# A change to a kernel

A Trainium2 kernel in raw Bass. Each change is traced through the code before it is run; then its result is given, and at the end why.

## The inputs

From the reference program:

~~~python
kernel_name = 'mk_conv_preact_d2_conv_nhwc768_r2_3e757d'
~~~

The reference program's inputs, by name, type and shape:

~~~text
x: float32 [4, 32, 32, 384]
L0_conv_in_proj_w: float32 [384, 384]
L0_conv_conv_w: float32 [192, 1, 3, 3]
L0_conv_conv_b: float32 [192]
L0_conv_x_proj_w: float32 [4, 56, 192]
L0_conv_dt_projs_w: float32 [4, 192, 24]
L0_conv_dt_projs_b: float32 [4, 192]
L0_conv_A_logs: float32 [768, 16]
L0_conv_Ds: float32 [768]
L0_conv_out_norm_g: float32 [192]
L0_conv_out_norm_b: float32 [192]
L0_conv_out_proj_w: float32 [384, 192]
L1_conv_router_w: float32 [4, 384]
L1_conv_router_b: float32 [4]
L1_conv_fc1_w: float32 [4, 96, 384]
L1_conv_fc1_b: float32 [4, 96]
L1_conv_fc2_w: float32 [4, 384, 96]
L1_conv_fc2_b: float32 [4, 384]
~~~

## The kernel

This version passes the check below. Parts that the changes do not touch are left out, as marked.

~~~python
from contextlib import ExitStack
import concourse.bass as bass
from concourse import mybir
F32 = mybir.dt.float32
BF16 = mybir.dt.bfloat16
ALU = mybir.AluOpType
ACT = mybir.ActivationFunctionType
AX_X = mybir.AxisListType.X
P = 128
BATCH = 4
HW = 32
L = HW * HW
C = 384
NC = C // P
GN_GROUPS = 32
DI = 192
HALF = DI - P
N = 16
R = 24
DIRS = 4
KIND = 3
PAIRS = BATCH // 2
TT = L // P
PAD = HW + 2
EXPERTS = 4
HID = 96
BANK = 512
PIECES = 3
PR = 32
KEPT = ("wout", "gam", "bet", "wr", "rb", "w1", "b1", "w2", "b2", "spread", "eyeb", "wdt", "apar", "dpar", "mask", "ones")
PROJ = 4
UNITS = 4 * BATCH
CG = 3
NP = N // 2
STEPS = NP * CG
BLK = 8
RING = 4
CROWS = 3
TRIPLES = 3
# ... lines 40 to 45 left out
def need(eng, semaphore, value):
    if isinstance(value, int) and value <= 0:
        return
    eng.wait_ge(semaphore, value)
# ... lines 50 to 52 left out
def halves():
    return [slice(q * BANK, (q + 1) * BANK) for q in range(L // BANK)]
def unit_of(u):
    return u // 4, u // 2 % 2, u % 2
def chunks_of(u):
# ... lines 58 to 82 stand in the diff
            return ctx.enter_context(nc.sbuf_tensor("h_" + name, shape, dt))
        def sem(name):
            return ctx.enter_context(nc.semaphore("h_" + name))
        eye, gavg = keep["eye"], keep["gavg"]
        win = sb("win", [P, NC, C])
        wx = sb("wx", [P, 4, P])
        conv_p = sb("conv_p", [P, KIND, 10])
        xin = [keep["area"][:, KIND * i:KIND * (i + 1)].rearrange("p a l -> p (a l)").rearrange("p (t c) -> p t c", c=C)
               for i in range(2)]
        xt = sb("xt", [P, 2, NC, L])
        xn = sb("xn", [P, 2, NC, L])
        xpad = sb("xpad", [P, KIND, PAD, PAD])
# ... lines 95 to 100 stand in the diff
        mv = sb("mv", [P, BATCH, NC, 2])
        gmean = sb("gmean", [P, BATCH, NC])
        dev = sb("dev", [P, BATCH, NC])
        chan_var = sb("chan_var", [P, BATCH, NC])
        rstd = sb("rstd", [P, BATCH, NC])
        std = sb("std", [P, BATCH, NC])
        eps = sb("eps", [P, 1])
        big = [ctx.enter_context(nc.psum_tensor(f"h_big{i}", [P, L], F32)) for i in range(2)]
        pz = [ctx.enter_context(nc.psum_tensor(f"h_pz{i}", [P, BANK], F32)) for i in range(2)]
        pst = ctx.enter_context(nc.psum_tensor("h_pst", [P, BANK], F32))
        weights_in = {name: sem(f"{name}_in") for name in ("eye", "gavg", "win", "conv_p", "wx")}
        x_in = [sem(f"x_in{b}") for b in range(BATCH)]
        xt_out = [sem(f"xt_out{b}") for b in range(BATCH)]
        borders = sem("borders")
        turned = sem("turned")
# ... lines 116 to 123 left out
        xpad_ready = sem("xpad_ready")
        z_done = sem("z_done")
        z_ready = sem("z_ready")
        z_out = sem("z_out")
        convolved = [sem(f"convolved{kind}") for kind in range(KIND)]
# ... lines 129 to 138 stand in the diff
        def use_t(b, c):
            return b * NC + c if b < 3 else b * NC + c + KIND
        def use_x(pair, kind):
            return 3 * NC + kind if pair == 0 else BATCH * NC + KIND + kind
        def use_p(pair, k):
            return BATCH * NC + PAIRS * KIND + xd(pair, k)
        emptied = {}
        for b in range(BATCH):
            for c in range(NC):
                emptied[use_t(b, c)] = (xt_ready, b * NC + c + 1)
        for pair in range(PAIRS):
# ... lines 150 to 154 left out
        def _(sp):
# ... lines 156 to 162 left out
            for b in range(BATCH):
                if b >= 2:
                    sp.wait_ge(turned, NC * (b - 1))
# ... lines 166 to 170 left out
            for b in range(BATCH):
                sp.wait_ge(xt_ready, NC * (b + 1))
                sp.dma_start(d["xt"][b].rearrange("c p l -> p c l"), xt[:, b % 2]).then_inc(xt_out[b], 16)
                if b == 1:
                    for name, src in keep_from.items():
                        sp.dma_start(keep[name][:], src).then_inc(shared["kept_in"], 16)
            for pair in range(PAIRS):
                if pair:
                    sp.wait_ge(turned, NC * BATCH)
                    sp.wait_ge(u_out, U_STORED)
# ... lines 181 to 192 stand in the diff
                    sp.dma_start(d["xd"][2 * pair + m, o], dbl[:, i % 2]).then_inc(xd_out[i % 2], 16)
            for b in range(BATCH):
# ... lines 195 to 200 stand in the diff
        def _(pe):
            pe.wait_ge(weights_in["eye"], 16)
            def big_for(use):
                if use >= 2:
                    pe.wait_ge(*emptied[use - 2])
                return big[use % 2]
            def transposes(b):
                pe.wait_ge(x_in[b], 16)
                for c in range(NC):
                    buf = big_for(use_t(b, c))
                    for t in range(TT):
                        mm = pe.transpose(buf[:, t * P:(t + 1) * P], xin[b % 2][:, t, c * P:(c + 1) * P], eye[:])
                    mm.then_inc(turned, 1)
            def averages(b, step):
# ... lines 215 to 222 left out
                else:
                    pe.wait_ge(var_stats, b + 1 if b < 2 else BATCH)
                for co in range(NC):
                    near = neighbours(co)
                    for ci in near:
                        rhs = mv[:, b, ci, 0:1] if step == 0 else chan_var[:, b, ci:ci + 1]
                        col = (b * 2 + step) * NC + co
                        mm = pe.matmul(pst[:, col:col + 1], gavg[:, ci * NC + co], rhs,
                                       start=(ci == near[0]), stop=(ci == near[-1]))
                mm.then_inc((mean_sums, var_sums)[step], 1)
            def in_proj_x(pair):
                pe.wait_ge(xn_ready, 2 * (pair + 1))
                pe.wait_ge(weights_in["win"], 16)
                for kind in range(KIND):
                    buf = big_for(use_x(pair, kind))
                    for q in halves():
                        if kind < 2:
                            for c in range(NC):
                                mm = pe.matmul(buf[:, q], win[:, c, 0:P], xn[:, kind, c, q], start=(c == 0), stop=(c == NC - 1))
                        else:
                            for b in range(2):
                                for c in range(NC):
                                    mm = pe.matmul(buf[b * HALF:(b + 1) * HALF, q], win[:, c, P:DI], xn[:, b, c, q],
                                                   start=(c == 0), stop=(c == NC - 1))
                    mm.then_inc(xh_done, 1)
            def in_proj_z(pair, tiles):
                for t in tiles:
                    i = pair * TT + t
                    need(pe, z_ready, i - 1)
                    for b in range(2):
                        for c in range(NC):
                            mm = pe.matmul(pz[i % 2][:, b * DI:(b + 1) * DI], xn[:, b, c, t * P:(t + 1) * P], win[:, c, DI:C],
                                           start=(c == 0), stop=(c == NC - 1))
                    mm.then_inc(z_done, 1)
            def x_proj(pair, tiles):
                for k in tiles:
                    o, b = k // 2, k % 2
                    src = xct if o else xc
                    pe.wait_ge(xct_ready if o else xc_ready, KIND * (pair + 1))
                    pe.wait_ge(weights_in["wx"], 16)
                    buf = big_for(use_p(pair, k))
                    rest_rows = slice(b * HALF, (b + 1) * HALF)
                    for q in halves():
                        pe.matmul(buf[:, q], wx[:, 2 * o], src[:, b, q], start=True, stop=False)
                        mm = pe.matmul(buf[:, q], wx[rest_rows, 2 * o + 1], src[rest_rows, 2, q], start=False, stop=True)
                    mm.then_inc(xd_done, 1)
# ... lines 269 to 291 left out
        def _(act):
            def copy_xt(b):
                for c in range(NC):
                    act.wait_ge(turned, b * NC + c + 1)
# ... lines 296 to 298 left out
                    nc.scalar.copy(xt[:, b % 2, c], big[use_t(b, c) % 2][:]).then_inc(xt_ready, 1)
            def root(b):
                act.wait_ge(var_sums, b + 1 if b < 2 else BATCH)
                nc.scalar.activation(std[:, b], pst[:, (b * 2 + 1) * NC:(b * 2 + 2) * NC], ACT.Sqrt,
                                     bias=eps[:]).then_inc(std_ready, 1)
            def fill_xpad(pair, kinds):
                act.wait_ge(borders, 1)
                for kind in kinds:
                    act.wait_ge(xh_done, pair * KIND + kind + 1)
                    need(act, convolved[kind], pair * 9)
                    nc.scalar.copy(xpad[:, kind, 1:HW + 1, 1:HW + 1],
                                   big[use_x(pair, kind) % 2][:].rearrange("p (h w) -> p h w", h=HW)).then_inc(xpad_ready, 1)
            def silu_z(pair, tiles):
                for t in tiles:
                    i = pair * TT + t
                    act.wait_ge(z_done, i + 1)
                    need(act, z_out, 16 * pair)
                    nc.scalar.activation(zt[:, t], pz[i % 2][:, 0:2 * DI], ACT.Silu).then_inc(z_ready, 1)
            def silu_conv(pair, kind):
# ... lines 318 to 331 stand in the diff
            root(1)
            copy_xt(2)
            fill_xpad(0, range(KIND))
            copy_xt(3)
# ... lines 336 to 357 left out
        def convolve(eng, pair, kind, taps=range(9)):
            eng.wait_ge(weights_in["conv_p"], 16)
            eng.wait_ge(xpad_ready, pair * KIND + kind + 1)
            need(eng, xc_ready, (KIND * (pair - 1) + kind + 1) if pair else 0)
            out = acc[:, kind].rearrange("p (h w) -> p h w", h=HW)
            for tap in taps:
                view = xpad[:, kind, tap // 3:tap // 3 + HW, tap % 3:tap % 3 + HW]
                w = conv_p[:, kind, tap:tap + 1]
                if tap == 0:
                    eng.tensor_scalar(out, view, w, None, ALU.mult).then_inc(convolved[kind], 1)
                else:
                    eng.wait_ge(convolved[kind], pair * 9 + tap)
                    eng.scalar_tensor_tensor(out, view, w, out, ALU.mult, ALU.add).then_inc(convolved[kind], 1)
        @block.vector
        def _(dve):
# ... lines 373 to 379 left out
            def channel_stats(b):
                for c in range(NC):
                    dve.wait_ge(xt_ready, b * NC + c + 1)
                    for h, q in enumerate(halves()):
                        last = nc.vector.bn_stats(st[:, c, h], xt[:, b % 2, c, q])
                    link(last)
                    last = nc.vector.bn_aggr(mv[:, b, c], st[:, c].rearrange("p a s -> p (a s)"))
                last.then_inc(chan_stats, 1)
# ... lines 388 to 394 left out
            def normalise(b):
# ... lines 396 to 398 left out
                for c in range(NC):
                    last = nc.vector.tensor_scalar(xn[:, b % 2, c], xt[:, b % 2, c], gmean[:, b, c:c + 1],
                                                   rstd[:, b, c:c + 1], ALU.subtract, ALU.mult)
                last.then_inc(xn_ready, 1)
# ... lines 403 to 420 left out
            convolve(dve, 1, 2)
        @block.gpsimd
        def _(pool):
            nc.gpsimd.memset(xpad[:], 0.0).then_inc(borders, 1)
# ... lines 425 to 434 stand in the diff
            return ctx.enter_context(nc.sbuf_tensor("s_" + name, shape, dt))
        def sem(name):
            return ctx.enter_context(nc.semaphore("s_" + name))
        eye, mask, rows, u01, u2, wdt = (keep[k] for k in ("eye", "mask", "rows", "u01", "u2", "wdt"))
        apar, dpar = keep["apar"], keep["dpar"]
        dd = keep["area"][:].rearrange("p a l -> p (a l)").rearrange("p (n k j) -> p n k j", n=N, k=BLK)
        amin = sb("amin", [P, UNITS // BATCH * STEPS])
        aneg = sb("aneg", [P, UNITS // BATCH * STEPS])
# ... lines 443 to 445 left out
        dt_of = zs.rearrange("p (k c) -> p k c", k=BLK)
        ut = sb("ut", [P, BLK, DI])
        dtut = sb("dtut", [P, 2, BLK, DI])
        bt = sb("bt", [P, 2, N, BLK])
        dup = sb("dup", [P, 2, CG, L])
        a = sb("a", [P, RING, L])
        h = sb("h", [P, TRIPLES * CG, L])
        crow = sb("crow", [P, CROWS, L])
        y01, y2 = ys["y01"], ys["y2"]
        pb = ctx.enter_context(nc.psum_tensor("s_pb", [P, 2, L], F32))
        py = ctx.enter_context(nc.psum_tensor("s_py", [P, L], F32))
        py2 = ctx.enter_context(nc.psum_tensor("s_py2", [P, BANK], F32))
# ... lines 458 to 463 stand in the diff
        aexp_ready = sem("aexp_ready")
        aneg_ready = sem("aneg_ready")
        dsum_ready = sem("dsum_ready")
        abs_ready = sem("abs_ready")
# ... lines 468 to 479 left out
        h_ready = sem("h_ready")
        hc_ready = sem("hc_ready")
        y_added = sem("y_added")
        y_taken = sem("y_taken")
        block = ctx.enter_context(nc.Block())
        LAST = UNITS * STEPS
        U_LOADED, ROWS_LOADED = 16 * 3, 16 * 2
# ... lines 487 to 493 stand in the diff
            rows_n = slice(4 * piece, 4 * piece + 4)
            shape = [P, 4 * BLK, HALF]
            tt(dd[:, rows_n].rearrange("p n k j -> p (n k) j"),
               bt[:, u % 2, rows_n].rearrange("p n k -> p (n k)").unsqueeze(2).broadcast_to(shape),
               mask[:].unsqueeze(1).broadcast_to(shape), ALU.mult).then_inc(built, 1)
        def round_cols(r):
            return slice(r * BANK, (r + 1) * BANK)
        def taken(b, o):
            return 2 * b + o
        @block.sync
        def _(sp):
# ... lines 505 to 513 stand in the diff
                sp.wait_ge(y_taken, 2 * (taken(b, o) + 1))
                part = slice(b % 2 * HALF, (b % 2 + 1) * HALF)
# ... lines 516 to 523 stand in the diff
                        sp.wait_ge(chunk_done, CHUNK[u, "BT", 0] + 1)
# ... lines 525 to 539 stand in the diff
            sp.wait_ge(chunk_done, len(CHUNK))
            sp.dma_start(ys["y0"][:], d["y"][0, 0].rearrange("t p l -> p t l")).then_inc(shared["y0_in"], 16)
            sp.dma_start(ys["y1"][:], d["y"][0, 1].rearrange("t p l -> p t l")).then_inc(shared["y1_in"], 16)
            store_y(BATCH - 1, 1)
        @block.tensor
        def _(pe):
            def chunk(u, what, i):
                b, o, s = unit_of(u)
                need(pe, chunk_taken, CHUNK[u, what, i])
                if what == "Z":
                    pe.wait_ge(rows_in, ROWS_LOADED * (u + 1))
                    for x in range(2):
                        mm = pe.matmul(pm[:, x * DI:(x + 1) * DI], tokens(rows[0:R + 1], 2 * i + x), wdt[:, o + 2 * s],
                                       start=True, stop=True)
                if what == "BT":
                    for blk in range(BLK):
# ... lines 556 to 576 stand in the diff
                step = u * STEPS + i
                if i == 0:
                    pe.wait_ge(dtu_ready, u + 1)
                if i % 6 == 0:
                    piece = i // 6
                    pe.wait_ge(d_pool if piece % 2 else d_act, 2 * u + piece // 2 + 1)
                need(pe, h_ready, step - 1)
                for blk in range(BLK):
                    for r in range(2):
                        here = slice(r * HALF, (r + 1) * HALF)
                        for par in range(2):
                            mm = pe.matmul(pb[par * HALF:(par + 1) * HALF, step % 2, r * BANK + blk:(r + 1) * BANK:BLK],
                                           dtut[here, u % 2, blk, g * HALF:(g + 1) * HALF], dd[here, 2 * n + par, blk],
                                           start=True, stop=True)
                mm.then_inc(b_row, 1)
            def add_y(n, part):
                b, o, s = unit_of(n // NP)
                first, last = n % (2 * NP) == 0, n % (2 * NP) == 2 * NP - 1
# ... lines 595 to 608 stand in the diff
                chunk(0, *what)
            for u in range(UNITS):
                for i in range(STEPS):
                    step = u * STEPS + i
                    spread_b(u, i)
                    if step >= LAG:
                        add_y((step - LAG) // CG, (step - LAG) % CG)
                    if u + 1 < UNITS:
                        for what in chunks_of(u + 1):
# ... lines 618 to 622 left out
        def _(act):
            def take_chunk(u, what, i):
                act.wait_ge(chunk_done, CHUNK[u, what, i] + 1)
                if what == "Z":
                    need(act, dtu_ready, u)
                    need(act, dt_ready, ROUNDS * u)
                    dst, src = zs[:, 2 * DI * i:2 * DI * (i + 1)], pm[:, 0:2 * DI]
                if what == "BT":
                    need(act, d_act, 2 * (u - 1))
                    need(act, d_pool, 2 * (u - 1))
                    dst = bt[:, u % 2].rearrange("p n k -> p k n")
                    src = pm[:, 0:BLK * N].rearrange("p (k n) -> p k n", k=BLK)
                if what == "UT":
# ... lines 636 to 643 stand in the diff
                    act.wait_ge(chunk_taken, CHUNK[u, "Z", 3] + 1)
                    nc.scalar.activation(ez, zs, ACT.Abs).then_inc(abs_ready, 1)
                if part == 1:
                    act.wait_ge(abs_ready, u + 1)
                    nc.scalar.activation(ez, ez, ACT.Exp, scale=-1.0).then_inc(exp_ready, 1)
                if part == 2:
                    act.wait_ge(exp_ready, u + 1)
                    nc.scalar.activation(wz, ez, ACT.Identity, bias=1.0).then_inc(w_ready, 1)
            def logarithm(u, r):
                act.wait_ge(exp_ready, u + 1)
                act.wait_ge(chunk_taken, CHUNK[u, "DUP", 0])
                need(act, dt_ready, ROUNDS * u + r)
                nc.scalar.activation(pm[:], ez[:, round_cols(r)], ACT.Ln, bias=1.0).then_inc(ln_ready, 1)
            def build_rows(u, piece, lo, hi):
                if lo == 0:
                    act.wait_ge(chunk_taken, CHUNK[u, "BT", 0] + 1)
                    need(act, b_row, STEPS * (u - 1) + 6 * (piece + 1) if u else 0)
                for at in range(lo, min(hi, 4 * BLK)):
                    n, blk = 4 * piece + at // BLK, at % BLK
                    row = nc.scalar.activation(dd[:, n, blk], mask[:], ACT.Identity, scale=bt[:, u % 2, n, blk:blk + 1])
                if hi >= 4 * BLK:
                    row.then_inc(d_act, 1)
            def share(k):
                return 4 * BLK * k // 12
            def decay(step):
                u, i = step // STEPS, step % STEPS
# ... lines 670 to 676 stand in the diff
            def take_y(b):
                act.wait_ge(y_added, CG * NP * 4 * (b + 1))
                act.wait_ge(y_stored[b // 2], Y_STORED // 4 * (2 * (b % 2) + 1))
                nc.scalar.copy(y01[:], py[:]).then_inc(y_taken, 1)
                nc.scalar.copy(y2[:], py2[:]).then_inc(y_taken, 1)
# ... lines 682 to 723 left out
        def _(dve):
            def softplus(u, r, part):
                at = round_cols(r)
                count = ROUNDS * u + r + 1
                if part == 0:
                    dve.wait_ge(w_ready, u + 1)
                    dve.wait_ge(ln_ready, count)
                    nc.vector.scalar_tensor_tensor(pm[:], wz[:, at], -1.0, pm[:], ALU.add, ALU.subtract).then_inc(short_ready, 1)
                if part == 1:
                    dve.wait_ge(short_ready, count)
                    nc.vector.tensor_tensor(pm[:], ez[:, at], pm[:], ALU.subtract).then_inc(log_ready, 1)
                if part == 2:
                    dve.wait_ge(log_ready, count)
                    nc.vector.scalar_tensor_tensor(pm[:], ez[:, at], LN2, pm[:], ALU.mult, ALU.max).then_inc(floor_ready, 1)
                if part == 3:
                    dve.wait_ge(floor_ready, count)
                    nc.vector.scalar_tensor_tensor(zs[:, at], zs[:, at], 0.0, pm[:], ALU.max, ALU.add).then_inc(dt_ready, 1)
            def times_u(u):
                dve.wait_ge(dt_ready, ROUNDS * (u + 1))
                dve.wait_ge(chunk_taken, CHUNK[u - u % 2, "UT", 3] + 1)
                need(dve, b_row, STEPS * (u - 1))
                nc.vector.tensor_tensor(dtut[:, u % 2].rearrange("p k c -> p (k c)"), zs, ut[:].rearrange("p k c -> p (k c)"),
                                        ALU.mult).then_inc(dtu_ready, 1)
            def take_y(b):
                dve.wait_ge(y_added, CG * NP * (4 * b + 2))
                dve.wait_ge(u_in, U_LOADED * (u_load(b, "skip") + 1))
                if b:
                    dve.wait_ge(y_stored[(b - 1) // 2], Y_STORED // 4 * (2 * ((b - 1) % 2) + 2))
# ... lines 752 to 761 stand in the diff
            dve.wait_ge(shared["kept_in"], 16 * len(KEPT))
            nc.vector.tensor_scalar(amin[:], apar[:], LOG_MAX, None, ALU.min).then_inc(amin_ready, 1)
            nc.vector.tensor_reduce(dsum[:], dpar[:], AX_X, ALU.add).then_inc(dsum_ready, 1)
            dve.wait_ge(dsum_ready, 1)
            for r in range(ROUNDS):
                for part in range(4):
                    softplus(0, r, part)
            times_u(0)
            for u in range(UNITS):
                b, o, s = unit_of(u)
                for i in range(STEPS):
                    step_h(u * STEPS + i)
                    if i == 6 and s == 0 and o == 1:
                        take_y(b)
                    if u + 1 < UNITS:
                        if 9 <= i < 15:
                            softplus(u + 1, (i - 9) // 2, (i - 9) % 2 * 2)
                            softplus(u + 1, (i - 9) // 2, (i - 9) % 2 * 2 + 1)
                        if i == 15:
                            times_u(u + 1)
# ... lines 782 to 802 stand in the diff
        eng.wait_ge(shared["y0_in"], 16 * (pair + 1))
        eng.wait_ge(shared["y1_in"], 16 * (pair + 1))
        whole = ys["y0"][:, kind].rearrange("p (h w) -> p h w", h=HW)
        tt(whole, whole, ys["y1"][:, kind].rearrange("p (w h) -> p h w", w=HW), ALU.add).then_inc(shared["sum_ready"], 1)
def tail(nc, d, keep, ys, shared):
    with ExitStack() as ctx:
        def sb(name, shape, dt=F32):
            return ctx.enter_context(nc.sbuf_tensor("t_" + name, shape, dt))
        def sem(name):
            return ctx.enter_context(nc.semaphore("t_" + name))
        eye, gavg, wout, gam, bet, wr, rb, w1, b1, w2, b2, spread, eyeb = (
# ... lines 814 to 848 left out
        big = [ctx.enter_context(nc.psum_tensor(f"t_big{i}", [P, L], F32)) for i in range(2)]
        small = [ctx.enter_context(nc.psum_tensor(f"t_small{i}", [P, BANK], F32)) for i in range(3)]
        stat = ctx.enter_context(nc.psum_tensor("t_stat", [P, BANK], F32))
        y0_in, y1_in, sum_ready = shared["y0_in"], shared["y1_in"], shared["sum_ready"]
        sz_in = sem("sz_in")
        xt_in = [sem(f"xt_in{b}") for b in range(BATCH)]
# ... lines 855 to 865 left out
        sums = sem("sums")
# ... lines 867 to 893 left out
        order = [("YT", 0, t) for t in range(TT)] + [("BK", 0, k) for k in range(KIND)]
# ... lines 895 to 911 left out
        def _(sp):
            sp.dma_start(sz[:].rearrange("p t b c -> p t (b c)"), d["sz"][0]).then_inc(sz_in, 16)
            sp.dma_start(xt[0], d["xt"][0].rearrange("c p l -> p c l")).then_inc(xt_in[0], 16)
            sp.wait_ge(shared["y_stored"][1], Y_STORED)
# ... lines 916 to 921 left out
            for b in range(BATCH):
                for t in range(TT):
                    i = b * TT + t
                    sp.wait_ge(small_taken, little.index(("F2", b, t)) + 1)
# ... lines 926 to 929 left out
            for i in range(4):
                sp.wait_ge(out_stored[i], 16 * BATCH * TT // 4)
        @block.tensor
        def _(pe):
            def y_to_tokens(pair, t):
                if t == 0:
                    pe.wait_ge(sum_ready, KIND * (pair + 1))
                for kind in range(KIND):
                    mm = pe.transpose(small_of("YT", pair, t)[:, kind * P:(kind + 1) * P], y0[:, kind, t * P:(t + 1) * P], eye[:])
                mm.then_inc(yt_done, 1)
            def gated_back(pair, kind):
                for t in range(TT):
                    if kind == 0:
                        pe.wait_ge(gate_ready, pair * TT + t + 1)
                    mm = pe.transpose(big_of("BK", pair, kind)[:, t * P:(t + 1) * P], gated[:, t, kind], eye[:])
                mm.then_inc(back_done, 1)
            def out_proj(b, c):
                pair, o = b // 2, b % 2
                r = slice(o * HALF, (o + 1) * HALF)
                pe.wait_ge(yg_ready, KIND * (pair + 1))
                for q in halves():
                    buf = big_of("OP", b, c)[:, q]
                    pe.matmul(buf, wout[:, 0, c * P:(c + 1) * P], yg[:, o, q], start=True, stop=False)
                    mm = pe.matmul(buf, wout[r, 1, c * P:(c + 1) * P], yg[r, 2, q], start=False, stop=True)
                mm.then_inc(op_done, 1)
            def average(b, step):
                pe.wait_ge(stats, 2 * b + step + 1)
                need(pe, lg_ready, b)
                for co in range(NC):
                    near = neighbours(co)
                    for ci in near:
                        rhs = mv[:, ci, 0:1] if step == 0 else chan_var[:, ci:ci + 1]
                        col = step * NC + co
                        mm = pe.matmul(stat[:, col:col + 1], gavg[:, ci * NC + co], rhs,
                                       start=(ci == near[0]), stop=(ci == near[-1]))
                mm.then_inc(sums, 1)
            def logits(b):
                pe.wait_ge(xn_ready, b + 1)
                for t in range(TT):
                    for c in range(NC):
                        mm = pe.matmul(stat[:, 64 + t * EXPERTS:64 + (t + 1) * EXPERTS], xn[:, b % 2, c, t * P:(t + 1) * P], wr[:, c],
                                       start=(c == 0), stop=(c == NC - 1))
                mm.then_inc(lg_done, 1)
            def first_layer(b, j):
                for q in halves():
                    for c in range(NC):
                        mm = pe.matmul(big_of("F1", b, j)[:, q], w1[:, c, j * P:(j + 1) * P], xn[:, b % 2, c, q],
# ... lines 977 to 1075 left out
        def _(pool):
            def gate(pair):
                pool.wait_ge(sz_in, 16 * (pair + 1))
                need(pool, back_done, KIND * pair)
                for t in range(TT):
                    pool.wait_ge(yln, pair * TT + t + 1)
                    nc.gpsimd.tensor_tensor(gated[:, t, 0:2], yt[:, t, :, 0:P], sz[:, t, :, 0:P], ALU.mult)
                    nc.gpsimd.tensor_tensor(gated[:, t, 2].rearrange("p (b c) -> p b c", b=2), yt[:, t, :, P:DI], sz[:, t, :, P:DI],
                                            ALU.mult).then_inc(gate_ready, 1)
# ... lines 1085 to 1088 left out
        def _(dve):
# ... lines 1090 to 1095 left out
            V = nc.vector
            def ln_stats(pair):
                for t in range(TT):
                    dve.wait_ge(small_taken, little.index(("YT", pair, t)) + 1)
                    for b in range(2):
                        last = V.bn_stats(ln_st[:, t, b], yt[:, t, b])
                link(last)
                for t in range(TT):
                    for b in range(2):
                        last = V.bn_aggr(ln_mv[:, t, b], ln_st[:, t, b])
                last.then_inc(ln_stat, 1)
            def ln_apply(pair):
                dve.wait_ge(ln_stat, pair + 1)
                for part in range(2):
                    tiles = range(part * TT // 2, (part + 1) * TT // 2)
                    for t in tiles:
                        for b in range(2):
                            last = V.scalar_tensor_tensor(yt[:, t, b], yt[:, t, b], ln_mv[:, t, b, 0:1], gam[:], ALU.subtract, ALU.mult)
# ... lines 1114 to 1117 left out
                    for t in tiles:
                        for b in range(2):
                            last = V.scalar_tensor_tensor(yt[:, t, b], yt[:, t, b], ln_r[:, t, b:b + 1], bet[:], ALU.mult, ALU.add)
                        last.then_inc(yln, 1)
            def residual(b, c):
# ... lines 1123 to 1127 left out
                for h, q in enumerate(halves()):
                    last = V.bn_stats(st[:, c, h], x1[:, b % 2, c, q])
                link(last)
                last = V.bn_aggr(mv[:, c], st[:, c].rearrange("p a s -> p (a s)"))
                if c == NC - 1:
                    last.then_inc(stats, 1)
# ... lines 1134 to 1140 left out
            def normalise(b):
# ... lines 1142 to 1144 left out
                for c in range(NC):
                    last = V.tensor_scalar(xn[:, b % 2, c], x1[:, b % 2, c], gmean[:, c:c + 1], rstd[:, c:c + 1], ALU.subtract, ALU.mult)
                last.then_inc(xn_ready, 1)
# ... lines 1148 to 1180 left out
            def weigh(b, j):
                dve.wait_ge(gelu_ready, NC * b + j + 1)
                dve.wait_ge(sp_done, NC * b + j + 1)
                V.tensor_tensor(hid[:, j], hid[:, j], big_of("SP", b, j)[:], ALU.mult).then_inc(hw_ready, 1)
            def split_b2():
# ... lines 1186 to 1194 left out
                V.tensor_copy(b2_parts[PR:2 * PR], b2_mid[PR:2 * PR]).then_inc(b2_ready, 1)
# ... lines 1196 to 1222 left out
def kept(nc, ctx, d):
    def sb(name, shape, dt=F32):
        return ctx.enter_context(nc.sbuf_tensor("k_" + name, shape, dt))
    keep = dict(
        eye=sb("eye", [P, P]), eyeb=sb("eyeb", [P, P], BF16), gavg=sb("gavg", [P, NC * NC, P]),
# ... lines 1228 to 1233 left out
    keep["rows"] = sb("rows", [2 * PR, L])
    keep["ones"] = keep["rows"][R:R + 1]
    keep["u01"] = sb("u01", [P, L])
    keep["u2"] = sb("u2", [P, BANK])
# ... lines 1238 to 1240 left out
    keep["mask"] = sb("mask", [P, HALF])
    from_dram = dict(wout=d["wout"], gam=d["ln_g"].partition_broadcast(P), bet=d["ln_b"].partition_broadcast(P), wr=d["wr"],
                     rb=d["rb"].partition_broadcast(P), w1=d["w1"], b1=d["b1"], w2=d["w2"], b2=d["b2"], spread=d["spread"],
                     eyeb=d["eyeb"], wdt=d["wdt"], apar=d["apar"], dpar=d["dpar"], mask=d["mask"], ones=d["ones"])
    return keep, from_dram
def bass_vision_mamba_moe(nc, x, eye, win, wx, gavg, conv_p, ones, wdt, apar, dpar, mask, wout, ln_g, ln_b, wr, rb, w1, b1, w2, b2, spread, eyeb, out):
    def scratch(name, shape, dt=F32):
        return nc.dram_tensor("scratch_" + name, shape, dt, kind="Internal").ap()
    d = dict(
        x=x.rearrange("b h w c -> b (h w) c"), eye=eye, win=win, wx=wx, gavg=gavg, conv_p=conv_p, ones=ones, wdt=wdt,
# ... lines 1251 to 1257 stand in the diff
        def sem(name):
            return ctx.enter_context(nc.semaphore(name))
        shared = dict(
            kept_in=sem("kept_in"),
            rows_in=sem("rows_in"), u_in=sem("u_in"),
            y_stored=[sem(f"y_stored{i}") for i in range(PAIRS)], y0_in=sem("y0_in"), y1_in=sem("y1_in"),
            sum_ready=sem("sum_ready"),
        )
        head(nc, d, keep, keep_from, shared)
        def sb(name, shape):
            return ctx.enter_context(nc.sbuf_tensor("y_" + name, shape, F32))
# ... lines 1269 to 1271 left out
def lay_out(np, a):
# ... lines 1273 to 1275 left out
    o["eye"] = np.eye(P, dtype=f)
    chunk = lambda w: np.ascontiguousarray(w.reshape(NC, P, -1).transpose(1, 0, 2))
    o["win"] = chunk(a["L0_conv_in_proj_w"].T)
    def by_kind(w):
        w = np.moveaxis(w, -1, 0)
        return np.stack([w[0:P], w[0:P], np.concatenate([w[P:], w[P:]])])
    wx = np.zeros((2, 2, P, P), f)
# ... lines 1283 to 1293 stand in the diff
    o["gavg"] = np.ascontiguousarray(g.reshape(NC, P, NC, P).transpose(1, 0, 2, 3).reshape(P, NC * NC, P))
    cp = np.concatenate([by_kind(a["L0_conv_conv_w"].reshape(DI, 9).T), by_kind(a["L0_conv_conv_b"][None])], -1)
    o["conv_p"] = np.ascontiguousarray(cp.transpose(1, 0, 2))
    wdt = np.zeros((R + 1, DIRS, DI), f)
    wdt[0:R] = a["L0_conv_dt_projs_w"].transpose(2, 0, 1)
    wdt[R] = a["L0_conv_dt_projs_b"]
    o["wdt"] = wdt
    logs = a["L0_conv_A_logs"].reshape(DIRS, CG, HALF, NP, 2)
# ... lines 1302 to 1343 left out
~~~

## The check

Each version is built for the chip and then run in the instruction-level simulator with its race detector on. The run must end, and the outputs must be finite and agree with the reference within bounds. A version can fail by a data race, a semaphore race, a deadlock, NaN or inf, wrong values, a read of memory that it has not written, or a refusal by the build. The simulator fills memory that was never written with NaN and refuses most reads of bytes that still belong to an earlier tile.

## Change 1, to the kernel above

~~~diff
--- before.py
+++ after.py
@@ -58,25 +58,33 @@
     order = [("Z", ch) for ch in range(4)] + [("BT", 0)]
     if u % 2 == 0:
         order += [("UT", ch) for ch in range(4)]
-    return order + [("DUP", i) for i in range(2 * CG)]
+    return order + [("DUP", i) for i in range(4)]
 CHUNK = {}
 for _u in range(UNITS):
     for _what in chunks_of(_u):
         CHUNK[(_u, *_what)] = len(CHUNK)
 def chunk_slot(what, i):
-    return {"Z": 0, "BT": 4, "UT": 5, "DUP": 17}[what] + i
+    return {"Z": 0, "BT": 4, "UT": 5, "DUP": 16}[what] + i
 def u_load(b, what):
     return 3 * b + ("flat", "turned", "skip").index(what)
+def by_block(t):
+    return t.rearrange("p (j k) -> p k j", k=BLK)
 def load_rows(sp, d, keep, shared, u):
     b, o, s = unit_of(u)
     rows = keep["rows"]
-    sp.dma_start(rows[0:R], d["xd"][b, o, 2 * PR + s * PR:2 * PR + s * PR + R]).then_inc(shared["rows_in"], 16)
-    sp.dma_start(rows[PR:PR + N], d["xd"][b, o, s * PR:s * PR + N]).then_inc(shared["rows_in"], 16)
-def load_u(sp, d, keep, shared, b, o):
+    sp.dma_start(rows[0:R], d["xd"][b, o, s * PR:s * PR + R]).then_inc(shared["rows_in"], 16)
+    sp.dma_start(rows[PR:PR + N], d["xd"][b, o, 2 * PR + s * N:2 * PR + (s + 1) * N]).then_inc(shared["rows_in"], 16)
+def load_u(sp, d, keep, shared, b, what):
     part = slice(b % 2 * HALF, (b % 2 + 1) * HALF)
-    sp.dma_start(keep["u01"][:], d["u"][b // 2, o, b % 2]).then_inc(shared["u_in"], 16)
-    for lh, q in enumerate(halves()):
-        sp.dma_start(keep["u2"][lh * HALF:(lh + 1) * HALF], d["u"][b // 2, o, 2, part, q]).then_inc(shared["u_in"], 16)
+    src = d["u"][b // 2] if what == "skip" else d["ub"][b // 2, ("flat", "turned").index(what)]
+    sp.dma_start(keep["u01"][:], src[b % 2]).then_inc(shared["u_in"], 16)
+    for lh in range(2):
+        dst, rest = keep["u2"][lh * HALF:(lh + 1) * HALF], src[2, part]
+        if what == "skip":
+            sp.dma_start(dst, rest[:, halves()[lh]]).then_inc(shared["u_in"], 16)
+        else:
+            sp.dma_start(dst.rearrange("c (k j) -> c k j", k=BLK),
+                         rest.rearrange("c (k r j) -> c k r j", k=BLK, r=2)[:, :, lh]).then_inc(shared["u_in"], 16)
 def head(nc, d, keep, keep_from, shared):
     with ExitStack() as ctx:
         def sb(name, shape, dt=F32):
@@ -95,6 +103,7 @@
         acc = sb("acc", [P, KIND, L])
         xc = sb("xc", [P, KIND, L])
         xct = sb("xct", [P, KIND, L])
+        xb = sb("xb", [P, 2, L])
         zt = sb("zt", [P, TT, 2 * DI])
         dbl = sb("dbl", [P, 2, L])
         st = sb("st", [P, NC, 2, 6])
@@ -129,10 +138,12 @@
         xc_ready = sem("xc_ready")
         xct_ready = sem("xct_ready")
         u_out = sem("u_out")
+        xb_ready = sem("xb_ready")
+        ub_out = [sem(f"ub_out{i}") for i in range(2)]
         xd_done = sem("xd_done")
         xd_taken = sem("xd_taken")
         xd_out = [sem(f"xd_out{i}") for i in range(2)]
-        U_STORED = 16 * 2 * KIND
+        U_STORED = 16 * KIND
         block = ctx.enter_context(nc.Block())
         def xd(pair, k):
             return pair * PROJ + k
@@ -181,12 +192,18 @@
                     for i in range(2):
                         sp.wait_ge(xd_out[i], 16 * PROJ // 2)
                     load_rows(sp, d, keep, shared, 0)
-                    load_u(sp, d, keep, shared, 0, 0)
+                    for i in range(2):
+                        sp.wait_ge(ub_out[i], 16 * KIND)
+                    load_u(sp, d, keep, shared, 0, "flat")
                 store_z(pair)
-                for o, (t, ready) in enumerate(((xc, xc_ready), (xct, xct_ready))):
+                for kind in range(KIND):
+                    sp.wait_ge(xc_ready, pair * KIND + kind + 1)
+                    sp.dma_start(d["u"][pair, kind], xc[:, kind]).then_inc(u_out, 16)
+                for o in range(2):
                     for kind in range(KIND):
-                        sp.wait_ge(ready, pair * KIND + kind + 1)
-                        sp.dma_start(d["u"][pair, o, kind], t[:, kind]).then_inc(u_out, 16)
+                        i = (pair * 2 + o) * KIND + kind
+                        sp.wait_ge(xb_ready, i + 1)
+                        sp.dma_start(d["ub"][pair, o, kind], xb[:, i % 2]).then_inc(ub_out[i % 2], 16)
                 for k in range(PROJ):
                     i, o, m = xd(pair, k), k // 2, k % 2
                     sp.wait_ge(xd_taken, i + 1)
@@ -195,6 +212,8 @@
                 sp.wait_ge(xt_out[b], 16)
             sp.wait_ge(z_out, 16 * PAIRS)
             sp.wait_ge(u_out, U_STORED * PAIRS)
+            for i in range(2):
+                sp.wait_ge(ub_out[i], 16 * KIND * PAIRS)
             for i in range(2):
                 sp.wait_ge(xd_out[i], 16 * PAIRS * PROJ // 2)
         @block.tensor
@@ -318,14 +337,16 @@
                 act.wait_ge(weights_in["conv_p"], 16)
                 act.wait_ge(convolved[kind], (pair + 1) * 9)
                 need(act, u_out, U_STORED * pair)
-                need(act, xct_ready, KIND * pair)
+                need(act, xb_ready, 2 * KIND * pair)
                 need(act, xd_done, PROJ * pair)
                 nc.scalar.activation(xc[:, kind], acc[:, kind], ACT.Silu, bias=conv_p[:, kind, 9:10]).then_inc(xc_ready, 1)
             def take_xd(pair, k):
                 i = xd(pair, k)
                 act.wait_ge(xd_done, i + 1)
                 need(act, xd_out[i % 2], 16 * (i // 2))
-                nc.scalar.copy(dbl[:, i % 2], big[use_p(pair, k) % 2][:]).then_inc(xd_taken, 1)
+                src = big[use_p(pair, k) % 2]
+                nc.scalar.copy(dbl[0:3 * PR, i % 2].rearrange("p (k j) -> p k j", k=BLK), by_block(src[0:3 * PR]))
+                nc.scalar.copy(dbl[3 * PR:P, i % 2], src[3 * PR:P, :]).then_inc(xd_taken, 1)
             copy_xt(0)
             copy_xt(1)
             root(0)
@@ -425,10 +446,16 @@
             for pair in range(PAIRS):
                 for kind in range(KIND):
                     pool.wait_ge(xc_ready, pair * KIND + kind + 1)
-                    need(pool, u_out, U_STORED * pair)
                     need(pool, xd_done, PROJ * pair)
                     nc.gpsimd.tensor_copy(xct[:, kind].rearrange("p (w h) -> p h w", w=HW),
                                           xc[:, kind].rearrange("p (h w) -> p h w", h=HW)).then_inc(xct_ready, 1)
+                for o, t in enumerate((xc, xct)):
+                    for kind in range(KIND):
+                        i = (pair * 2 + o) * KIND + kind
+                        pool.wait_ge(xct_ready, KIND * (pair + 1))
+                        need(pool, ub_out[i % 2], 16 * (i // 2))
+                        nc.gpsimd.tensor_copy(xb[:, i % 2].rearrange("p (k j) -> p k j", k=BLK), by_block(t[:, kind]))\
+                          .then_inc(xb_ready, 1)
 def scan(nc, d, keep, ys, shared):
     with ExitStack() as ctx:
         def sb(name, shape, dt=F32):
@@ -458,6 +485,7 @@
         pm = ctx.enter_context(nc.psum_tensor("s_pm", [P, BANK], F32))
         rows_in, u_in, y_stored = shared["rows_in"], shared["u_in"], shared["y_stored"]
         crow_in = [sem(f"crow_in{i}") for i in range(CROWS)]
+        dup_in = [sem(f"dup_in{g}") for g in range(CG)]
         chunk_done = sem("chunk_done")
         chunk_taken = sem("chunk_taken")
         amin_ready = sem("amin_ready")
@@ -487,7 +515,7 @@
         def flow(s):
             return slice(None, None, -1) if s else slice(None)
         def tokens(t, blk):
-            return t[:, blk::BLK]
+            return t[:, blk * P:(blk + 1) * P]
         def build_d(eng, tt, u, piece, built):
             eng.wait_ge(chunk_taken, CHUNK[u, "BT", 0] + 1)
             need(eng, b_row, STEPS * (u - 1) + 6 * (piece + 1) if u else 0)
@@ -505,9 +533,9 @@
             def load_crow(n):
                 u = n // NP
                 b, o, s = unit_of(u)
-                need(sp, hc_ready, n - CROWS + 1)
+                need(sp, hc_ready, 2 * (n - CROWS + 1))
                 for par in range(2):
-                    row = d["xd"][b, o, s * PR + N + 2 * (n % NP) + par]
+                    row = d["xd"][b, o, 3 * PR + s * N + 2 * (n % NP) + par]
                     sp.dma_start(crow[par * HALF:(par + 1) * HALF, n % CROWS], row.partition_broadcast(HALF))\
                       .then_inc(crow_in[n % CROWS], 16)
             def store_y(b, o):
@@ -516,8 +544,16 @@
                 sp.dma_start(d["y"][b // 2, o, b % 2], y01[:]).then_inc(y_stored[b // 2], 16)
                 for lh, q in enumerate(halves()):
                     sp.dma_start(d["y"][b // 2, o, 2, part, q], y2[lh * HALF:(lh + 1) * HALF]).then_inc(y_stored[b // 2], 16)
+            def double(u, groups):
+                for g in groups:
+                    sp.wait_ge(chunk_taken, CHUNK[u, "DUP", 1 if g < 2 else 3] + 1)
+                    have = slice(HALF, P) if g == 1 else slice(0, HALF)
+                    lack = slice(0, HALF) if g == 1 else slice(HALF, P)
+                    sp.dma_start(dup[lack, u % 2, g], dup[have, u % 2, g]).then_inc(dup_in[g], 16)
             for u in range(UNITS):
                 b, o, s = unit_of(u)
+                if u == 0:
+                    double(0, range(CG))
                 for n in range(NP):
                     load_crow(u * NP + n)
                     if n == 0 and u + 1 < UNITS:
@@ -525,15 +561,17 @@
                         load_rows(sp, d, keep, shared, u + 1)
                         if s == 1 and o == 0:
                             sp.wait_ge(chunk_done, CHUNK[u - 1, "UT", 3] + 1)
-                            load_u(sp, d, keep, shared, b, 1)
+                            load_u(sp, d, keep, shared, b, "turned")
                         if s == 1 and o == 1:
                             sp.wait_ge(y_taken, 2 * (taken(b, 0) + 1))
-                            load_u(sp, d, keep, shared, b + 1, 0)
+                            load_u(sp, d, keep, shared, b + 1, "flat")
                     if n == 3 and s == 0 and u:
                         store_y(*unit_of(u - 1)[:2])
                     if n == 5 and s == 1 and o == 0:
                         sp.wait_ge(chunk_done, CHUNK[u + 1, "UT", 3] + 1)
-                        load_u(sp, d, keep, shared, b, 0)
+                        load_u(sp, d, keep, shared, b, "skip")
+                    if n == 7 and u + 1 < UNITS:
+                        double(u + 1, range(CG))
             sp.wait_ge(y_stored[0], Y_STORED)
             sp.wait_ge(dtu_ready, UNITS)
             sp.wait_ge(dt_ready, ROUNDS * UNITS)
@@ -556,21 +594,19 @@
                         mm = pe.transpose(pm[:, blk * N:(blk + 1) * N], tokens(rows[PR:PR + N], blk), eye[PR:PR + N, PR:PR + N])
                 if what == "UT":
                     pe.wait_ge(u_in, U_LOADED * (u_load(b, ("flat", "turned")[o]) + 1))
-                    for x in range(2):
-                        blk = 2 * i + x
-                        pe.transpose(pm[:, x * DI:x * DI + P], tokens(u01[:], blk), eye[:])
-                        for lh in range(2):
-                            part = slice(lh * HALF, (lh + 1) * HALF)
-                            mm = pe.matmul(pm[part, x * DI + P:(x + 1) * DI], tokens(u2[part], blk), eye[part, part],
-                                           start=True, stop=True)
+                    for lh in range(2):
+                        part = slice(lh * HALF, (lh + 1) * HALF)
+                        for x in range(2):
+                            blk = 2 * i + x
+                            pe.matmul(pm[part, x * DI + P:(x + 1) * DI], u2[part, blk * HALF:(blk + 1) * HALF], eye[part, part],
+                                      start=True, stop=True)
+                        mm = pe.transpose(pm[:, lh * DI:lh * DI + P], tokens(u01[:], 2 * i + lh), eye[:])
                 if what == "DUP":
                     pe.wait_ge(dt_ready, ROUNDS * (u + 1))
-                    g, r = i // 2, i % 2
+                    r, chans = i % 2, slice(0, P) if i < 2 else slice(P, DI)
                     here = slice(r * HALF, (r + 1) * HALF)
                     for blk in range(BLK):
-                        for par in range(2):
-                            mm = pe.matmul(pm[par * HALF:(par + 1) * HALF, blk::BLK], dt_of[here, blk, g * HALF:(g + 1) * HALF],
-                                           eye[here, here], start=True, stop=True)
+                        mm = pe.transpose(pm[0:chans.stop - chans.start, blk::BLK], dt_of[here, blk, chans], eye[here, here])
                 mm.then_inc(chunk_done, 1)
             def spread_b(u, i):
                 n, g = i // CG, i % CG
@@ -595,14 +631,17 @@
                 if first and part == 0:
                     need(pe, y_taken, 2 * taken(b, o))
                 at = n % TRIPLES * CG
-                if part < 2:
-                    pe.wait_ge(hc_ready, n + 1)
-                    q = halves()[part]
-                    for g in range(2):
-                        mm = pe.matmul(py[g * HALF:(g + 1) * HALF, q], mask[:], h[:, at + g, q], start=first, stop=last)
-                else:
-                    for lh, q in enumerate(halves()):
-                        mm = pe.matmul(py2[lh * HALF:(lh + 1) * HALF], mask[:], h[:, at + 2, q], start=first, stop=last)
+                pe.wait_ge(hc_ready, 2 * n + (1 if part == 0 else 2))
+                for r in range(2):
+                    here = slice(r * HALF, (r + 1) * HALF)
+                    into = (part + r) % CG
+                    opens, closes = first and part == (0, 0, 1)[into], last and part == (2, 1, 2)[into]
+                    for x in range(2):
+                        if into < 2:
+                            dst, src = py[x * HALF:(x + 1) * HALF, halves()[into]], h[here, at + x, halves()[into]]
+                        else:
+                            dst, src = py2[x * HALF:(x + 1) * HALF], h[here, at + 2, halves()[x]]
+                        mm = pe.matmul(dst, eye[here, here], src, start=opens, stop=closes)
                 mm.then_inc(y_added, 1)
             pe.wait_ge(shared["kept_in"], 16 * len(KEPT))
             for what in chunks_of(0):
@@ -636,8 +675,10 @@
                     need(act, dtu_ready, u)
                     dst, src = ut[:, 2 * i:2 * i + 2], pm[:, 0:2 * DI].rearrange("p (x c) -> p x c", x=2)
                 if what == "DUP":
-                    g, r = i // 2, i % 2
-                    dst, src = dup[:, u % 2, g, r * BANK:(r + 1) * BANK], pm[:]
+                    cols = halves()[i % 2]
+                    if i < 2:
+                        nc.scalar.copy(dup[HALF:P, u % 2, 1, cols], pm[HALF:P])
+                    dst, src = dup[0:HALF, u % 2, 0 if i < 2 else 2, cols], pm[0:HALF]
                 nc.scalar.copy(dst, src).then_inc(chunk_taken, 1)
             def exponent(u, part):
                 if part == 0:
@@ -670,7 +711,7 @@
                 n, g = i // CG, i % CG
                 b, o, s = unit_of(u)
                 if n == 0:
-                    act.wait_ge(chunk_taken, CHUNK[u, "DUP", 2 * g + 1] + 1)
+                    act.wait_ge(dup_in[g], 16 * (u + 1))
                 need(act, h_ready, step - RING + 1)
                 col = ((o + 2 * s) * CG + g) * NP + n
                 nc.scalar.activation(a[:, step % RING], dup[:, u % 2, g], ACT.Exp, scale=aneg[:, col:col + 1]).then_inc(a_ready, 1)
@@ -752,10 +793,10 @@
                 nc.vector.scalar_tensor_tensor(y01[:], u01[:], dsum[:, 0:1], py[:], ALU.mult, ALU.add).then_inc(y_taken, 1)
                 nc.vector.scalar_tensor_tensor(y2[:], u2[:], dsum[:, 1:2], py2[:], ALU.mult, ALU.add).then_inc(y_taken, 1)
             def step_h(step):
-                s, n, g = step // STEPS % 2, step // CG, step % CG
+                s, n = step // STEPS % 2, step // CG
                 dve.wait_ge(b_row, step + 1)
                 dve.wait_ge(a_ready, step + 1)
-                need(dve, y_added, CG * (n - TRIPLES) + (2 if g < 2 else 3))
+                need(dve, y_added, CG * (n - TRIPLES + 1))
                 f = flow(s)
                 nc.vector.tensor_tensor_scan(h[:, step % (TRIPLES * CG), f], a[:, step % RING, f], pb[:, step % 2, f], 0.0,
                                              ALU.mult, ALU.add).then_inc(h_ready, 1)
@@ -782,21 +823,22 @@
             add_orientations(dve, nc.vector.tensor_tensor, ys, shared, 0)
         @block.gpsimd
         def _(pool):
-            def times_c(n):
-                at = n % TRIPLES * CG
-                pool.wait_ge(h_ready, CG * (n + 1))
+            def times_c(n, groups):
+                at, c = n % TRIPLES * CG, crow[:, n % CROWS]
                 pool.wait_ge(crow_in[n % CROWS], 32 * (n // CROWS + 1))
-                nc.gpsimd.tensor_tensor(h[:, at:at + CG], h[:, at:at + CG],
-                                        crow[:, n % CROWS].unsqueeze(1).broadcast_to([P, CG, L]), ALU.mult).then_inc(hc_ready, 1)
+                pool.wait_ge(h_ready, CG * n + groups.stop)
+                here = h[:, at + groups.start:at + groups.stop]
+                nc.gpsimd.tensor_tensor(here, here, c.unsqueeze(1).broadcast_to([P, groups.stop - groups.start, L]),
+                                        ALU.mult).then_inc(hc_ready, 1)
             pool.wait_ge(shared["kept_in"], 16 * len(KEPT))
             build_d(pool, nc.gpsimd.tensor_tensor, 0, 1, d_pool)
             for u in range(UNITS):
-                for i in range(STEPS):
-                    if i % CG == CG - 1:
-                        times_c((u * STEPS + i) // CG)
-                    if i == 5:
+                for n in range(NP):
+                    times_c(u * NP + n, range(0, 2))
+                    times_c(u * NP + n, range(2, CG))
+                    if n == 1:
                         build_d(pool, nc.gpsimd.tensor_tensor, u, 3, d_pool)
-                    if i == 14 and u + 1 < UNITS:
+                    if n == 4 and u + 1 < UNITS:
                         build_d(pool, nc.gpsimd.tensor_tensor, u + 1, 1, d_pool)
 def add_orientations(eng, tt, ys, shared, pair):
     for kind in range(KIND):
@@ -1251,7 +1293,7 @@
         apar=apar, dpar=dpar, mask=mask, wout=wout, ln_g=ln_g, ln_b=ln_b, wr=wr, rb=rb, w1=w1, b1=b1, w2=w2, b2=b2, spread=spread, eyeb=eyeb,
         out=out.rearrange("b h w c -> b (h w) c"),
         xt=scratch("xt", (BATCH, NC, P, L)), sz=scratch("sz", (PAIRS, P, TT, 2 * DI)),
-        xd=scratch("xd", (BATCH, 2, P, L)), u=scratch("u", (PAIRS, 2, KIND, P, L)), y=scratch("y", (PAIRS, 2, KIND, P, L)),
+        xd=scratch("xd", (BATCH, 2, P, L)), u=scratch("u", (PAIRS, KIND, P, L)), ub=scratch("ub", (PAIRS, 2, KIND, P, L)), y=scratch("y", (PAIRS, 2, KIND, P, L)),
     )
     with ExitStack() as ctx:
         keep, keep_from = kept(nc, ctx, d)
@@ -1283,11 +1325,10 @@
     xw = a["L0_conv_x_proj_w"].transpose(0, 2, 1)
     for r in range(2):
         w = xw[2 * r:2 * r + 2]
-        wx[:, 0, :, r * PR:(r + 1) * PR] = w[:, 0:P, R:]
-        wx[:, 0, :, (2 + r) * PR:(2 + r) * PR + R] = w[:, 0:P, 0:R]
-        for rows in (slice(0, HALF), slice(HALF, P)):
-            wx[:, 1, rows, r * PR:(r + 1) * PR] = w[:, P:, R:]
-            wx[:, 1, rows, (2 + r) * PR:(2 + r) * PR + R] = w[:, P:, 0:R]
+        for at, part in ((r * PR, slice(0, R)), (2 * PR + r * N, slice(R, R + N)), (3 * PR + r * N, slice(R + N, R + 2 * N))):
+            cols = slice(at, at + part.stop - part.start)
+            wx[:, 0, :, cols] = w[:, 0:P, part]
+            wx[:, 1, 0:HALF, cols] = wx[:, 1, HALF:P, cols] = w[:, P:, part]
     o["wx"] = np.ascontiguousarray(wx.reshape(4, P, P).transpose(1, 0, 2))
     ch = np.arange(C) // (C // 32)
     g = (ch[:, None] == ch[None, :]).astype(f) / f(C // 32)
~~~

### Trace

1. Hunks in order.
- `chunks_of`, `chunk_slot`: DUP goes from 6 to 4 chunks, slots 16..19.
- `by_block`, `load_rows`, `load_u`: xd row map, u01/u2 layout, new DRAM `ub`.
- Head: `xb` [P,2,L], `xb_ready`, `ub_out[2]`, `U_STORED` = 48.
- Head sync: u stored once, ub stored twice, new waits.
- Head ACT: `need(act, xb_ready, ...)`; `take_xd` splits its copy.
- Head pool: one u_out wait removed, xb copies added.
- Scan: `dup_in[3]`, contiguous `tokens`, crow rows and counts, `double`.
- Scan PE: UT, DUP and `add_y` rewritten. Scan ACT: DUP evacuation, decay wait.
- Scan DVE: `step_h` wait. Scan pool: `times_c` in two parts.
- Scratch shapes and the wx column map.

2. Do the xd rows agree between producer and readers? wx columns: dt at r*32 (24 wide), B at 64+16r, C at 96+16r. `load_rows` reads s*32 to s*32+24 and 64+16s to 80+16s. The crow row is 96+16s+2(n%8)+par. All three agree; the gap columns are zero from `np.zeros`, so stored rows are finite. `take_xd` permutes rows 0..95 to block order and leaves C rows 96..127 natural, which is what crow needs. Starts 0 and 96 are distinct quadrants, both fp32.

3. Token order. Block order puts token l = 8j+k at column k*128+j. `tokens(t, blk)` takes 128 contiguous columns, the same tokens as the old `blk::BLK`. For u2, `"c (k r j) -> c k r j"` at r = lh stores column 64*blk+j for partition 64*lh+j; UT reads `blk * HALF:(blk + 1) * HALF` into `pm[part, ...]`, so it lands on the right partitions. The transpose with `2 * i + lh` fills `lh * DI`, covering x = 0 and 1. The "skip" load keeps natural order from `d["u"]`, which `take_y` combines with py in natural order. Each load is still three DMAs, 48 counts.

4. Head pool and xb. i runs 0..11. `need(pool, ub_out[i % 2], 16 * (i // 2))`: i=0 and 1 need nothing; i=2 needs 16, given by store 0; i=11 needs 80, given by stores 1,3,5,7,9. Each pair gives 3 stores per parity, 48, matching `16 * KIND` before the flat load and 96 at the end.
   Does removing `need(pool, u_out, ...)` expose xct? Nothing stores xct now. Its readers are x_proj, covered by `xd_done`, and the pool's own xb copies. Pair 1's xct write waits for `xc_ready` 4, and ACT gives that only after `xb_ready` 6, so both are covered.
   xc in pair 1 waits for u_out 48, xb_ready 6 and xd_done 4: every reader is counted.

5. Head cycle? sync issues u stores, six ub stores, then xd stores. xb copies need only xct and earlier ub stores; ACT's `take_xd(0,2)` needs xd store 0, which sits behind ub stores that do not depend on it. `store_z` keeps its position. No circle forms in the printed lines.

6. DUP. `pe.transpose(pm[0:128, blk::BLK], dt_of[here, blk, 0:P], eye[here, here])`: input [64,128], identity [64,64], output [128,64] at columns 8j+blk of half r, the natural order. Chunks 2 and 3 give channels 128..191 on pm[0:64]. ACT puts pm[64:128] in dup[64:128] of g=1 and pm[0:64] in dup[0:64] of g=0 or 2. The first copy carries no increment; the later ACT instruction does, and the Trainium skill states strict FIFO for that queue and completion-fired updates.
   `double` fills exactly the missing half per g. g=0 and 1 wait for DUP 1, g=2 for DUP 3. Decay waits `16 * (u + 1)`; one DMA per g per unit. Who may overwrite dup[u%2] early? Unit u+2's ACT copies come after decay of u, which waited for that DMA; unit u+2's DMA follows those copies. Every byte decay reads has a writer first.

7. Can `double` block sync? In unit 0 it precedes crow loads, but DUP(0) needs rows, wdt and softplus, none from crow. At n=7 it waits for unit u+1's DUP 3, slot 19. Dt_ready for u+1 comes from DVE at i=14, before PE's step-16 chunk; spread_b(u,16) needs steps through 14 only. Decay(u+1,0) follows all of unit u's decays, so n=7 is reachable. The ACT schedule lines are left out; the slots only moved earlier, 17..22 to 16..19, and 16 follows the last softplus slot.

8. `add_y`. Part 0: r=0 to into 0, r=1 to into 1. Part 1: r=0 to 1, r=1 to 2. Part 2: r=0 to 2, r=1 to 0. Each destination gets both r once. Opening parts (0,0,1) and closing parts (2,1,2) match the first and last visits. Each `start` covers one bank and one 64-partition half, so no second group's bits are cleared. Part 0 reads only at and at+1, `2n+1`; others wait `2n+2`.
   Row tiles 0 and 64 write one bank at different times: part 0 ends in bank 1 with r=1, part 1 begins there with r=0. In the loop spread_b's 32 matmuls lie between; in the closing flush, left out, they might be neighbours. The skill warns that different row tiles must not reach one bank at the same time while it also says matmuls complete in program order. This remains a small risk, unproven.

9. `step_h` reuses a slot after `CG * (n - TRIPLES + 1)`: at n=3, count 3, all parts of n=0. This is needed, since part 2 now reads at and at+1. Cycle? The add for index 3n-7 is issued at PE step 3n-7+LAG, whose spread_b needs h through 3n-9+LAG; free if LAG is at most 8. LAG is left out; the old g=0 wait allowed up to 9, so only 9 exactly would break.

10. `times_c`: h_ready 3n+2, then 3n+3; two increments per n. Crow reuse waits `2 * (n - CROWS + 1)`: at n=3, 2, both parts of n=0. Build positions are the same as i=5 and i=14.

11. Space: xb adds 8192 bytes. Visible head buffers sum to about 135 KB; keep is partly hidden, roughly 65 to 70 KB, under about 208 KiB, but the total cannot be formed exactly.

12. Nothing found leads to a certain failure. The riskiest new access is decay's read of the DMA-filled half of dup, closed by `act.wait_ge(dup_in[g], 16 * (u + 1))`. Residual doubts are the hidden LAG, the ACT schedule and row-tile adjacency. The forecast is that it should pass.

Verdict before the run: it passes the check (chance of passing: 76 in 100).

### Result

The version failed with a data race.

~~~text
PsumBankConflict: PSUM bank conflict (core 0): PE WRITE(s_py) and the earlier PE WRITE(s_py) both use PSUM bank 5, partitions 0-31, and nothing orders them: the earlier instruction is PE instruction #675 and engine PE is only synchronized with PE instructions through #640. PSUM collision: two Tensor Engine matmuls from different row tiles (stationary operands at SBUF partitions 64 and 0, tiling mode 64x64) write the same PSUM bank quadrant (partitions 0-63 and 0-63) without ordering. The PE array runs different row tiles of one tiling mode concurrently; on trn2 this is NRT error 1004 (PSUM_COLLISION) at 4 or more fp32 columns per matmul and silently wrong sums at 1-2 columns.
Prior Instruction I-2043 :  PE Matmult out=[dt.float32@s_py_set+512:[[1024, 64], [1, 512]]] in=[dt.float32@s_h_set+590336:[[9216, 64], [1, 512]], dt.float32@k_eye_set+8256:[[128, 64], [1, 64]]] start_tensor_calc=True stop_tensor_calc=False tile_size=(64, 64) tile_position=(64, 0) 
Current Instruction I-2079 :  PE Matmult wait:S[s_hc_ready]>=2 out=[dt.float32@s_py_set+512:[[1024, 64], [1, 512]]] in=[dt.float32@s_h_set+512:[[9216, 64], [1, 512]], dt.float32@k_eye_set:[[128, 64], [1, 64]]] start_tensor_calc=False stop_tensor_calc=False tile_size=(64, 64) tile_position=(0, 0) 
~~~

## Trying a fix

Step 8 named this. I-2043 is part 0's `r=1` write to `s_py` bank 5 from row 64; I-2079 is part 1's `r=0` write from row 0. Synchronization reaches #640, short of #675. `add_y` needs a completion wait on the preceding part, also between part 2 and the next part 0.

~~~diff
--- before.py
+++ after.py
@@ -632,4 +632,5 @@
                     need(pe, y_taken, 2 * taken(b, o))
                 at = n % TRIPLES * CG
+                need(pe, y_added, CG * n + part)
                 pe.wait_ge(hc_ready, 2 * n + (1 if part == 0 else 2))
                 for r in range(2):
~~~

Before part `part` of `n`, exactly `CG * n + part` increments precede it, each on its part's last matmul, so every earlier `add_y` write is ordered. Inside a part the two row tiles use different banks, and `spread_b` keeps each `r` in its own bank. PE waits only for its own earlier work, so no new cycle forms. The hidden `LAG`, the ACT schedule and a later fault remain as risks; a pass is likely. Chance of passing: 85 in 100.

The patched version passed the check.

The run confirms the wait: every change of row tile on a `py` or `py2` bank is now ordered, and the check found nothing further; the patched version was not run on a chip. It cures the fault. The split into row halves stays, with its two banks per part. No other printed place needs the same mend.

## Why change 1 failed

The deciding rule stands in the message and in the Trainium skill's PSUM page: different row tiles must not write one bank at the same time, and software must order them. Before the change `mask[:]` contracted all 128 partitions, so `add_y` used a single row tile. On a chip the skill gives error 1004 for such writes at 4 or more fp32 columns per matmul, and these have 512; whether this pair overlaps behind the intervening `spread_b` was not run.

The trace in hindsight. Step 8 reached the place and let it go. It set against the shared bank that "spread_b's 32 matmuls lie between" and that matmuls complete in program order, and called the rest "a small risk, unproven". It also placed the doubt in the unseen closing flush, although the printed loop already contains the pair. Its words "at different times" had no wait behind them, and it named one of the three such pairs between one part and the next: part 1 to part 2 on `py2` and part 2 to the next part 0 on the first bank of `py` are the others.

Intervening work on the same queue does not order row tiles, so a wait had to be found. Following `pe.wait_ge(hc_ready, 2 * n + (1 if part == 0 else 2))` and the `h_ready` wait of `spread_b` back for n=0 would have shown that none exists: each reaches only a `b_row` that lies before part 0's add. For the `hc_ready` chain this takes a `LAG` of at least 2; its value is left out, and the message's #640 agrees with it. Step 12 then called decay's read of `dup` the riskiest new access, while the fault lay in the writes of `add_y`.

The counts in steps 4, 6, 7 and 9 hold on recounting. Step 9's doubt about `LAG` was not borne out: the patched version passed with that `step_h` wait unchanged.

To carry over. When matmuls from different row tiles of one tiling mode write the same quadrants of one PSUM bank, as the 64-row halves of a split contraction do here, find for each change of row tile on that bank a semaphore wait or an explicit drain that covers the earlier tile's last matmul; queue order and matmuls in between do not count as one.
